# A change to a kernel

A Trainium2 kernel in Tile for eight cores. Each change is traced through the code before it is run; then its result is given, and at the end why.

## The reference

~~~python
import numpy as np
import jax
import jax.numpy as jnp
def _softmax(x, axis=-1):
    return jax.nn.softmax(x, axis=axis)
def _gelu(x):
    return jax.nn.gelu(x, approximate=True)
def _silu(x):
    return jax.nn.silu(x)
def _sigmoid(x):
    return jax.nn.sigmoid(x)
def _layernorm(x, axis=-1, eps=1e-05):
    m = jnp.mean(x, axis=axis, keepdims=True)
    v = jnp.var(x, axis=axis, keepdims=True)
    return (x - m) / jnp.sqrt(v + eps)
def _scatter_add(tgt, idx, src, axis=0):
    return tgt.at[idx].add(src)
def _segment_sum(src, seg, n):
    return jax.ops.segment_sum(src, seg, n)
kernel_name = 'mk_xattn_seq_d1_seqx_r4_71cd49'
def setup_float32(seed: int=0):
    np.random.seed(seed)
    _w = jnp.asarray
    def _rec_inputs():
        import jax
        import jax.numpy as jnp
        _rk = jax.random.key(0)
        x = -0.000125 + 0.9999 * jax.random.normal(jax.random.fold_in(_rk, 1), (16, 112, 512), jnp.float32)
        _lenS = 112 - jax.random.randint(jax.random.fold_in(_rk, 7), (16,), 0, max(1, 112 // 4) + 1, jnp.int32)
        _lenS2 = 375 - jax.random.randint(jax.random.fold_in(_rk, 8), (16,), 0, max(1, 375 // 4) + 1, jnp.int32)
        _ctx_1024P = jax.random.normal(jax.random.fold_in(_rk, 11), (16, 16, 256), jnp.float32)
        _ctx_1024c = jax.random.dirichlet(jax.random.fold_in(_rk, 511), 0.3 * jnp.ones((16,), jnp.float32), (16, 375))
        _ctx_1024t = jnp.einsum('bsk,bkd->bsd', _ctx_1024c, _ctx_1024P)
        _ctx_1024t = _ctx_1024t * jax.lax.rsqrt(jnp.mean(jnp.square(_ctx_1024t)) + 1e-12) * 0.953939
        ctx_1024 = 4.13588e-05 + 0.999923 * (_ctx_1024t + 0.3 * jax.random.normal(jax.random.fold_in(_rk, 611), (16, 375, 256), jnp.float32))
        return (x, ctx_1024)
    x, ctx_1024 = _rec_inputs()
    def _L0_xattn_setup():
        import jax, jax.numpy as jnp
        import numpy as np
        EPS = 1e-06
        def _rmsnorm(x, w):
            var = jnp.mean(jnp.square(x), axis=-1, keepdims=True)
            return x * jax.lax.rsqrt(var + EPS) * w
        key = jax.random.key(0)
        ks = jax.random.split(key, 6)
        B, N, M = (4, 1024, 512)
        d_model, memory_dim = (512, 256)
        hidden_states = jax.random.normal(ks[0], (B, N, d_model), dtype=jnp.float32)
        memory = jax.random.normal(ks[1], (B, M, memory_dim), dtype=jnp.float32)
        W_mem = jax.random.normal(ks[2], (d_model, memory_dim), dtype=jnp.float32) / np.sqrt(memory_dim)
        W_gate = jax.random.normal(ks[3], (d_model, 2 * d_model), dtype=jnp.float32) / np.sqrt(2 * d_model)
        b_gate = jax.random.normal(ks[4], (d_model,), dtype=jnp.float32) * 0.01
        norm_w = jnp.ones((d_model,), dtype=jnp.float32)
        return {'hidden_states': hidden_states, 'memory': memory, 'W_mem': W_mem, 'W_gate': W_gate, 'b_gate': b_gate, 'norm_w': norm_w}
    _L0_xattn_all = _L0_xattn_setup()
    _L0_xattn_in = {k: v for k, v in _L0_xattn_all.items() if k in ('W_mem', 'W_gate', 'b_gate', 'norm_w')}
    del _L0_xattn_all
    return {'x': x, 'ctx_1024': ctx_1024, 'L0_xattn_W_mem': _L0_xattn_in['W_mem'], 'L0_xattn_W_gate': _L0_xattn_in['W_gate'], 'L0_xattn_b_gate': _L0_xattn_in['b_gate'], 'L0_xattn_norm_w': _L0_xattn_in['norm_w']}
def reference_float32(x, ctx_1024, L0_xattn_W_mem, L0_xattn_W_gate, L0_xattn_b_gate, L0_xattn_norm_w):
    import jax
    import jax.numpy as jnp
    def _L0_xattn_ref(hidden_states, memory, W_mem, W_gate, b_gate, norm_w):
        import jax, jax.numpy as jnp
        import numpy as np
        EPS = 1e-06
        def _rmsnorm(x, w):
            var = jnp.mean(jnp.square(x), axis=-1, keepdims=True)
            return x * jax.lax.rsqrt(var + EPS) * w
        D = hidden_states.shape[-1]
        memory_proj = jnp.einsum('bme,de->bmd', memory, W_mem)
        scores = jnp.einsum('bnd,bmd->bnm', hidden_states, memory_proj) / jnp.sqrt(jnp.float32(D))
        attn = jax.nn.softmax(scores, axis=-1)
        memory_context = jnp.einsum('bnm,bmd->bnd', attn, memory_proj)
        gate_input = jnp.concatenate([hidden_states, memory_context], axis=-1)
        gate = jax.nn.sigmoid(jnp.einsum('bnf,df->bnd', gate_input, W_gate) + b_gate)
        fused = hidden_states + gate * memory_context
        return _rmsnorm(fused, norm_w)
    x = _L0_xattn_ref(x, ctx_1024, L0_xattn_W_mem, L0_xattn_W_gate, L0_xattn_b_gate, L0_xattn_norm_w)
    return x
_drawn_inputs = setup_float32
def setup_float32(seed=0):
    import zlib
    import numpy as np
    out = dict(_drawn_inputs(seed))
    spreads = {'L0_xattn_norm_w': (1.0, 0.2)}
    factors = {'L0_xattn_b_gate': 50.776}
    for name, (base, spread) in spreads.items():
        noise = np.random.default_rng([zlib.crc32(name.encode()), seed]).standard_normal(out[name].shape)
        drawn = base * np.exp(spread * noise) if base else spread * noise
        out[name] = jnp.asarray(drawn.astype(out[name].dtype))
    for name, factor in factors.items():
        out[name] = (out[name] * factor).astype(out[name].dtype)
    return out
def setup_inputs():
    return {k: jnp.asarray(v).astype(jnp.bfloat16) for k, v in setup_float32(0).items()}
def reference(**inputs):
    out = reference_float32(**{k: v.astype(jnp.float32) for k, v in inputs.items()})
    return jax.tree.map(lambda v: v.astype(jnp.bfloat16), out)
~~~

## The kernel

This version passes the check below.

~~~python
from concourse import mybir
from concourse.libnrt import (
    CoreAddress,
    get_dma_mask_from_physical,
    logical_to_physical_core_id,
)
AF = mybir.ActivationFunctionType
ALU = mybir.AluOpType
AX = mybir.AxisListType
BF = mybir.dt.bfloat16
F32 = mybir.dt.float32
I32 = mybir.dt.int32
SP = mybir.EngineType.SP
POOL = mybir.EngineType.Pool
PE = mybir.EngineType.PE
ACT = mybir.EngineType.Activation
DVE = mybir.EngineType.DVE
NB = 2
N = 112
D = 512
E = 256
M = 375
MP = 125
MT = 3
EPS = 1e-6
FS = D // 8
def input_shard_spec():
    axes = ("core_a", "core_b", "hbm")
    return {
        "x": (axes, None, None),
        "ctx_1024": (axes, None, None),
        "L0_xattn_W_gate": (axes, None),
    }
def kernel(tc, ins, outs):
    nc = tc.nc
    x, mem = ins["x"], ins["ctx_1024"]
    w, wg = ins["L0_xattn_W_mem"], ins["L0_xattn_W_gate"]
    bg, nw = ins["L0_xattn_b_gate"], ins["L0_xattn_norm_w"]
    out = outs[0]
    groups = [list(range(8))]
    with tc.sbuf_pool(name="sb", bufs=1) as sb, tc.psum_pool(name="ps", bufs=1) as ps:
        xn = [sb.tile([N, D], BF, name=f"xn{b}") for b in range(NB)]
        wn = [sb.tile([128, 2, E], BF, name=f"wn{i}") for i in range(2)]
        mn = [sb.tile([MP, MT, E], BF, name=f"mn{b}") for b in range(NB)]
        wgs = sb.tile([FS, 2 * D], BF, name="wgs")
        bgb = sb.tile([N, D], BF, name="bgb")
        nwb = sb.tile([N, D], BF, name="nwb")
        ident = sb.tile([128, 128], BF, name="ident")
        zer = sb.tile([128, D], BF, name="zer")
        epst = sb.tile([128, 1], F32, name="epst")
        mhalf = sb.tile([N, 1], F32, name="mhalf")
        junk = sb.tile([128, 1], F32, name="junk")
        nc.vector.memset(zer[:], 0.0)
        mv = mem.rearrange("b (p t) e -> p b t e", t=MT)
        wv = w.rearrange("(k p) e -> p k e", p=128)
        nc.sync.dma_start(out=xn[0][:], in_=x[0])
        nc.sync.dma_start(out=mn[0][:], in_=mv[:, 0])
        nc.sync.dma_start(out=wn[0][:], in_=wv[:, 0:2])
        nc.sync.dma_start(out=wn[1][:], in_=wv[:, 2:4])
        nc.sync.dma_start(out=wgs[:], in_=wg[:, :])
        nc.sync.dma_start(
            out=bgb[:], in_=bg.rearrange("(o f) -> o f", o=1).broadcast_to([N, D])
        )
        nc.sync.dma_start(out=xn[1][:], in_=x[1])
        nc.sync.dma_start(out=mn[1][:], in_=mv[:, 1])
        nc.sync.dma_start(
            out=nwb[:], in_=nw.rearrange("(o f) -> o f", o=1).broadcast_to([N, D])
        )
        nc.gpsimd.memset(ident[:], 1.0)
        nc.gpsimd.affine_select(
            out=ident[:], in_=ident[:], pattern=[[-1, 128]],
            compare_op=ALU.is_equal, fill=0.0, base=0, channel_multiplier=1,
        )
        nc.vector.memset(epst[:], EPS)
        nc.gpsimd.memset(mhalf[:], -0.5)
        recv = sb.tile([N, 7, NB, D], BF, name="recv")
        mine = [sb.tile([N, D], BF, name=f"mine{b}") for b in range(NB)]
        xT = [sb.tile([128, 4, N], BF, name=f"xT{b}") for b in range(NB)]
        qT = [sb.tile([128, 2, N], BF, name=f"qT{b}") for b in range(NB)]
        mT = [sb.tile([128, 2, M], BF, name=f"mT{b}") for b in range(NB)]
        wT = sb.tile([128, 2, D], BF, name="wT")
        w2T = sb.tile([128, 4, FS], BF, name="w2T")
        part1 = [sb.tile([128, 2, FS], BF, name=f"part1{i}") for i in range(2)]
        partg = sb.tile([128, 2, FS], BF, name="partg")
        full1 = [sb.tile([128, 8, 2, FS], BF, name=f"full1{i}") for i in range(2)]
        fullg = sb.tile([128, 8, 2, FS], BF, name="fullg")
        PT = [sb.tile([MP, MT, N], BF, name=f"PT{b}") for b in range(NB)]
        PTl = sb.tile([MP, N], BF, name="PTl")
        cT = [sb.tile([128, 2, N], BF, name=f"cT{b}") for b in range(NB)]
        def tp():
            return ps.tile([128, 1024], BF, name="tp", tag="tp", bufs=3)
        def mm(shape, name):
            return ps.tile(shape, F32, name=name, tag="mm", bufs=2)
        H = D // 2
        halves = (slice(0, H), slice(H, D))
        g0 = [ps.tile([N, D], F32, name=f"gt0{h}") for h in range(2)]
        g1 = ps.tile([N, D], F32, name="gt1")
        gt = (
            ((halves[0], g0[0][:, 0:H]), (halves[1], g0[1][:, 0:H])),
            ((halves[0], g1[:, 0:H]), (halves[1], g0[0][:, 0:H])),
        )
        def warm(b, n=D):
            nc.tensor.matmul(
                (g0[0], g1, g0[1])[b][:, 0:n], lhsT=zer[:, 0:N], rhs=zer[:, 0:n], start=True, stop=False,
                skip_group_check=True,
            )
        def x_tr(b):
            pt = tp()
            for k in range(4):
                nc.tensor.transpose(
                    pt[:, k * N : (k + 1) * N], xn[b][:, k * 128 : (k + 1) * 128],
                    ident[0:N, 0:N],
                )
            src = pt[:, 0 : 4 * N].rearrange("p (k n) -> p k n", k=4)
            if b == 0:
                for ks in (slice(0, 2), slice(2, 4)):
                    nc.vector.tensor_copy(out=xT[b][:, ks], in_=src[:, ks])
            else:
                nc.vector.tensor_copy(out=xT[b][:], in_=src)
        def q_mm(b):
            qp = (
                mm([128, 2, N], "qp") if b == 0
                else ps.tile([128, 2, N], F32, name="qq", tag="tp", bufs=3)
            )
            for i in range(2):
                for et in range(2):
                    for j in range(2):
                        k = 2 * i + j
                        nc.tensor.matmul(
                            qp[:, et, :], lhsT=wn[i][:, j, et * 128 : (et + 1) * 128],
                            rhs=xT[b][:, k], start=(k == 0 and et == 0),
                            stop=(k == 3 and et == 1), skip_group_check=True,
                        )
            if b == 0:
                nc.vector.tensor_scalar_mul(qT[b][:], qp[:], float(D) ** -0.5)
            else:
                nc.scalar.mul(qT[b][:], qp[:], float(D) ** -0.5)
        def m_tr(b):
            for ets in ((0,), (1,)) if b == 0 else ((0, 1),):
                pt = tp()
                for et in ets:
                    for t in range(MT):
                        nc.tensor.transpose(
                            pt[:, et * 384 + t * 128 : et * 384 + t * 128 + MP],
                            mn[b][:, t, et * 128 : (et + 1) * 128], ident[0:MP, 0:MP],
                        )
                lo, hi = ets[0], ets[-1] + 1
                dst = mT[b][:, lo:hi].rearrange("p e (t m) -> p e t m", t=MT)
                src = pt[:, 0:768].rearrange("p (e t m) -> p e t m", e=2, t=MT)
                yield lambda: nc.vector.tensor_copy(
                    out=dst, in_=src[:, lo:hi, :, 0:MP]
                )
        def w_tr(et):
            pt = tp()
            for k in range(4):
                nc.tensor.transpose(
                    pt[:, k * 128 : (k + 1) * 128],
                    wn[k // 2][:, k % 2, et * 128 : (et + 1) * 128], ident[:],
                )
            return lambda: nc.scalar.mul(wT[:, et, :], pt[:, 0:D], 0.5)
        def wg_tr():
            pt = tp()
            for c in range(8):
                nc.tensor.transpose(
                    pt[:, c * FS : (c + 1) * FS], wgs[:, c * 128 : (c + 1) * 128],
                    ident[0:FS, 0:FS],
                )
            src = pt[:, 0 : 8 * FS].rearrange("p (c f) -> p c f", c=8)
            for i in range(2):
                nc.scalar.copy(part1[i][:], src[:, 2 * i : 2 * i + 2])
            nc.scalar.copy(w2T[:], src[:, 4:8])
        def g_mm():
            gp = mm([128, 2, FS], "gp")
            for et in range(2):
                for k in range(4):
                    nc.tensor.matmul(
                        gp[:, et, :], lhsT=wn[k // 2][:, k % 2, et * 128 : (et + 1) * 128],
                        rhs=w2T[:, k, :], start=(k == 0), stop=(k == 3),
                    )
            nc.scalar.copy(partg[:], gp[:])
        sps, dgs, Ps = {}, {}, {}
        def s_mm(b):
            sps[b] = mm([N, M], "sp")
            for et in range(2):
                nc.tensor.matmul(
                    sps[b][:], lhsT=qT[b][:, et, :], rhs=mT[b][:, et, :],
                    start=(et == 0), stop=(et == 1),
                )
        nmx = [sb.tile([N, 1], F32, name=f"nmx{b}") for b in range(NB)]
        rs = [sb.tile([N, 1], F32, name=f"rs{b}") for b in range(NB)]
        ssum = [sb.tile([N, 1], F32, name=f"ssum{b}") for b in range(NB)]
        def smax(b):
            nc.vector.reduce_max(nmx[b][:], sps[b][:], axis=AX.X, negate=True)
        def sexp(b):
            Ps[b] = sb.tile([N, M], BF, name=f"P{b}")
            nc.scalar.activation(
                Ps[b][:], sps[b][:], AF.Exp, bias=nmx[b][:], scale=1.0,
                accum_out=ssum[b][:],
            )
        def sdiag(b):
            nc.vector.reciprocal(rs[b][:], ssum[b][:])
            dgs[b] = sb.tile([N, N], BF, name=f"dg{b}")
            nc.vector.tensor_scalar_mul(dgs[b][:], ident[0:N, 0:N], rs[b][:])
        def pt_of(b, t):
            return PTl[:] if (b, t) == (0, 2) else PT[b][:, t, :]
        def p_tr(b):
            pp = mm([MP, MT, N], "pp")
            last = ps.tile([MP, N], F32, name="pl", tag="tp", bufs=3) if b == 0 else None
            for t in range(MT):
                nc.tensor.matmul(
                    last[:] if (b, t) == (0, 2) else pp[:, t, :],
                    lhsT=Ps[b][:, t * MP : (t + 1) * MP], rhs=dgs[b][:],
                    start=True, stop=True,
                )
            if b == 0:
                nc.vector.tensor_copy(out=PT[b][:, 0:2], in_=pp[:, 0:2])
                nc.scalar.copy(PTl[:], last[:])
            else:
                nc.scalar.copy(PT[b][:], pp[:])
        def c_mm(b):
            for et in range(2):
                cp = (
                    mm([128, N], "cp") if et == 0
                    else ps.tile([128, N], F32, name="cq", tag="tp", bufs=3)
                )
                for t in range(MT):
                    nc.tensor.matmul(
                        cp[:], lhsT=mn[b][:, t, et * 128 : (et + 1) * 128],
                        rhs=pt_of(b, t), start=(t == 0), stop=(t == MT - 1),
                    )
                nc.scalar.copy(cT[b][:, et, :], cp[:])
        def bias(b, i=0):
            c, g = gt[b][i]
            if b != i:
                nc.vector.tensor_copy(out=g, in_=bgb[:, c])
            else:
                nc.scalar.copy(g, bgb[:, c])
        def gx_mm(b, ks=range(4), sel=(0, 1)):
            for k in ks:
                for c, g in (gt[b][i] for i in sel):
                    nc.tensor.matmul(
                        g, lhsT=xT[b][:, k, :],
                        rhs=full1[k // 2][:, c.start // FS : c.stop // FS, k % 2, :],
                        start=False, stop=False, skip_group_check=True,
                    )
        cxs = ([], [])
        def gate_mm(b, i):
            c, g = gt[b][i]
            for et in range(2):
                nc.tensor.matmul(
                    g, lhsT=cT[b][:, et, :],
                    rhs=fullg[:, c.start // FS : c.stop // FS, et, :],
                    start=False, stop=(et == 1), skip_group_check=True,
                )
        def cx_mm(b, i):
            cx = ps.tile([N, D], F32, name=f"cx{b}", tag="tp", bufs=3)[:, 0:H]
            cxs[b].append(cx)
            for et in range(2):
                nc.tensor.matmul(
                    cx, lhsT=cT[b][:, et, :], rhs=wT[:, et, halves[i]],
                    start=(et == 0), stop=(et == 1),
                )
        th = [sb.tile([N, D], BF, name=f"th{b}") for b in range(NB)]
        gc = [sb.tile([N, D], BF, name=f"gc{b}") for b in range(NB)]
        fu = [sb.tile([N, D], BF, name=f"fu{b}") for b in range(NB)]
        fw = [sb.tile([N, D], BF, name=f"fw{b}") for b in range(NB)]
        sq = [sb.tile([N, D], BF, name=f"sq{b}") for b in range(NB)]
        def tanh(b, i):
            nc.scalar.activation(th[b][:, halves[i]], gt[b][i][1], AF.Tanh, scale=0.5)
        def mix(b, i):
            h = halves[i]
            nc.vector.scalar_tensor_tensor(
                gc[b][:, h], th[b][:, h], 1.0, cxs[b][i], op0=ALU.add, op1=ALU.mult
            )
        def addx(b, i):
            h = halves[i]
            nc.vector.tensor_add(fu[b][:, h], gc[b][:, h], xn[b][:, h])
        ms = sb.tile([N, 1], F32, name="ms")
        rr0 = sb.tile([N, 1], F32, name="rr0")
        def norm_pool():
            nc.vector.tensor_tensor_reduce(
                sq[0][:], fu[0][:], fu[0][:], 1.0 / D, EPS, ALU.mult, ALU.add, ms[:],
            )
            nc.gpsimd.tensor_tensor(rr0[:], ms[:], mhalf[:], op=ALU.pow)
            nc.vector.tensor_mul(fw[0][:], fu[0][:], nwb[:])
        def last0():
            nc.vector.tensor_scalar_mul(mine[0][:], fw[0][:], rr0[:])
        def norm_act(b):
            ss = [sb.tile([N, 1], F32, name=f"ss{b}{i}") for i in range(2)]
            nc.scalar.activation(
                sq[b][:, halves[0]], fu[b][:, halves[0]], AF.Square,
                scale=float(D) ** -0.5, accum_out=ss[0][:],
            )
            nc.vector.tensor_tensor_reduce(
                sq[b][:, halves[1]], fu[b][:, halves[1]], fu[b][:, halves[1]],
                1.0 / D, EPS, ALU.mult, ALU.add, ss[1][:],
            )
            nc.vector.tensor_mul(fw[b][:], fu[b][:], nwb[:])
            rr = sb.tile([N, 1], F32, name=f"rr{b}")
            nc.scalar.activation(
                rr[:], ss[1][:], AF.Abs_reciprocal_sqrt, scale=1.0, bias=ss[0][:]
            )
            nc.vector.tensor_scalar_mul(mine[b][:], fw[b][:], rr[:])
        with tc.manual_schedule(engines={PE, ACT, DVE}):
            nc.scalar.activation(junk[:], epst[:], AF.Exp)
            for i in range(4):
                warm(i % 3)
            x_tr(0)
            warm(0, 256)
            for ev in m_tr(0):
                ev()
            q_mm(0)
            bias(0, 0)
            bias(0, 1)
            wg_tr()
            s_mm(0)
            smax(0)
            w_tr(0)()
            x_tr(1)
            (ev_m1,) = m_tr(1)
            sexp(0)
            ev_m1()
            g_mm()
            pieces = ((full1[0], part1[0]), (full1[1], part1[1]), (fullg, partg))
            with tc.collective(
                replica_groups=groups, shared_outs=[p[0][:] for p in pieces], sems=3
            ) as cg:
                for i, (dst, src) in enumerate(pieces):
                    cg.remote_dma_broadcast_einops(
                        dst[:].rearrange("p r c f -> p r (c f)"),
                        src[:].rearrange("p c f -> p (c f)"),
                        remote_sem=cg.sems[i], repeat="R p f -> S p R f",
                    )
                for i, (dst, src) in enumerate(pieces):
                    cg.wait_inc(cg.sems[i], 16, acquire=[dst[:]])
            q_mm(1)
            gx_mm(0, (0,))
            sdiag(0)
            ev_w1 = w_tr(1)
            p_tr(0)
            ev_w1()
            s_mm(1)
            smax(1)
            gx_mm(0, (1,))
            c_mm(0)
            bias(1, 0)
            sexp(1)
            gx_mm(0, (2, 3))
            gate_mm(0, 0)
            cx_mm(0, 0)
            gate_mm(0, 1)
            cx_mm(0, 1)
            tanh(0, 0)
            tanh(0, 1)
            sdiag(1)
            bias(1, 1)
            p_tr(1)
            gx_mm(1, sel=(0,))
            gx_mm(1, (0,), sel=(1,))
            c_mm(1)
            gx_mm(1, (1, 2, 3), sel=(1,))
            for i in range(2):
                gate_mm(1, i)
                cx_mm(1, i)
            for i in range(2):
                mix(0, i)
            for i in range(2):
                addx(0, i)
            for i in range(2):
                tanh(1, i)
            nc.scalar.activation(junk[:], epst[:], AF.Abs_reciprocal_sqrt)
            norm_pool()
            last0()
            for i in range(2):
                mix(1, i)
            for i in range(2):
                addx(1, i)
            norm_act(1)
        parts = (
            (range(1, 2), range(2, 5, 2), range(5, 7), range(3, 4), range(7, 8)),
            (range(1, 2), range(2, 5, 2), range(5, 7), range(3, 4), range(7, 8)),
        )
        base = (0, len(parts[0]))
        with tc.collective(
            replica_groups=groups, shared_outs=[recv[:]], sems=sum(map(len, parts))
        ) as cc:
            ov = out.rearrange("(r b) n d -> n r b d", b=NB)
            for arm in tc.SwitchCoreId([POOL, SP], n=128):
                rank = arm.logical % 8
                root = arm.logical - rank
                rp = logical_to_physical_core_id(root)
                addr = CoreAddress.from_physical(rp)
                def mask_of(r):
                    return get_dma_mask_from_physical(
                        logical_to_physical_core_id(root + r), rp
                    )
                if rank == 0:
                    cc.wait_entry_barrier(synchronizes=[recv[:]])
                    nc.sync.dma_start(out=ov[:, 0, 0], in_=mine[0][:])
                    for b in range(NB):
                        for g, part in enumerate(parts[b]):
                            rows = slice(part.start, part.stop, part.step)
                            slots = slice(part.start - 1, part.stop - 1, part.step)
                            if b == 0 and 7 in part:
                                nc.sync.dma_start(out=ov[:, 0, 1], in_=mine[1][:])
                            inc = sum(mask_of(r).bit_count() for r in part)
                            cc.wait_inc(
                                cc.sems[base[b] + g], inc,
                                acquire=[recv[:, slots, b, :]],
                            )
                            nc.sync.dma_start(
                                out=ov[:, rows, b], in_=recv[:, slots, b, :]
                            )
                else:
                    for b in range(NB):
                        g = [rank in part for part in parts[b]].index(True)
                        cc.remote_dma(
                            recv[:, rank - 1, b, :], mine[b][:],
                            remote_sem=cc.sems[base[b] + g],
                            pid=addr.pnc, routing_id=addr.rid,
                            dma_engine_mask=mask_of(rank),
                        )
~~~

## The check

Each version is built for the chip and then run in the instruction-level simulator with its race detector on. The run must end, and the outputs must be finite and agree with the reference within bounds. A version can fail by a data race, a semaphore race, a deadlock, NaN or inf, wrong values, a read of memory that it has not written, or a refusal by the build. The simulator fills memory that was never written with NaN and refuses most reads of bytes that still belong to an earlier tile. Tile gives a tile its slot at its first write; tiles of one tag take their slots in the order in which the code first writes them, while other ready work may be reordered; a deadlock over slots is found when the kernel is built.

## Change 1, to the kernel above

~~~diff
--- before.py
+++ after.py
@@ -63,9 +63,9 @@
         )
         nc.sync.dma_start(out=xn[1][:], in_=x[1])
         nc.sync.dma_start(out=mn[1][:], in_=mv[:, 1])
-        nc.sync.dma_start(
-            out=nwb[:], in_=nw.rearrange("(o f) -> o f", o=1).broadcast_to([N, D])
-        )
+        nwv = nw.rearrange("(o f) -> o f", o=1).broadcast_to([N, D])
+        for lo, hi in ((0, 40), (40, 80), (80, N)):
+            nc.sync.dma_start(out=nwb[lo:hi], in_=nwv[lo:hi])
         nc.gpsimd.memset(ident[:], 1.0)
         nc.gpsimd.affine_select(
             out=ident[:], in_=ident[:], pattern=[[-1, 128]],
@@ -97,7 +97,7 @@
         g1 = ps.tile([N, D], F32, name="gt1")
         gt = (
             ((halves[0], g0[0][:, 0:H]), (halves[1], g0[1][:, 0:H])),
-            ((halves[0], g1[:, 0:H]), (halves[1], g0[0][:, 0:H])),
+            ((halves[0], g1[:, 0:H]), (halves[1], g0[0][:, H:D])),
         )
         def warm(b, n=D):
             nc.tensor.matmul(
@@ -231,10 +231,12 @@
                 nc.scalar.copy(cT[b][:, et, :], cp[:])
         def bias(b, i=0):
             c, g = gt[b][i]
-            if b != i:
+            if b == i == 0:
+                nc.vector.tensor_copy(out=g0[0][:], in_=bgb[:])
+            elif b == 0:
+                nc.scalar.copy(g, bgb[:, c])
+            else:
                 nc.vector.tensor_copy(out=g, in_=bgb[:, c])
-            else:
-                nc.scalar.copy(g, bgb[:, c])
         def gx_mm(b, ks=range(4), sel=(0, 1)):
             for k in ks:
                 for c, g in (gt[b][i] for i in sel):
@@ -276,11 +278,20 @@
             h = halves[i]
             nc.vector.tensor_add(fu[b][:, h], gc[b][:, h], xn[b][:, h])
         ms = sb.tile([N, 1], F32, name="ms")
+        junkw = sb.tile([N, H], BF, name="junkw")
         rr0 = sb.tile([N, 1], F32, name="rr0")
+        ss00 = sb.tile([N, 1], F32, name="ss00")
+        def square0():
+            nc.scalar.activation(
+                junkw[:], fu[0][:, 0:H], AF.Square,
+                scale=float(D) ** -0.5, accum_out=ss00[:],
+            )
         def norm_pool():
             nc.vector.tensor_tensor_reduce(
-                sq[0][:], fu[0][:], fu[0][:], 1.0 / D, EPS, ALU.mult, ALU.add, ms[:],
-            )
+                sq[0][:, halves[1]], fu[0][:, halves[1]], fu[0][:, halves[1]],
+                1.0 / D, EPS, ALU.mult, ALU.add, ms[:],
+            )
+            nc.gpsimd.tensor_tensor(ms[:], ms[:], ss00[:], op=ALU.add)
             nc.gpsimd.tensor_tensor(rr0[:], ms[:], mhalf[:], op=ALU.pow)
             nc.vector.tensor_mul(fw[0][:], fu[0][:], nwb[:])
         def last0():
@@ -347,25 +358,26 @@
             sexp(1)
             gx_mm(0, (2, 3))
             gate_mm(0, 0)
+            gate_mm(0, 1)
             cx_mm(0, 0)
-            gate_mm(0, 1)
             cx_mm(0, 1)
             tanh(0, 0)
             tanh(0, 1)
             sdiag(1)
-            bias(1, 1)
             p_tr(1)
+            mix(0, 0)
+            mix(0, 1)
+            addx(0, 0)
+            square0()
+            addx(0, 1)
             gx_mm(1, sel=(0,))
             gx_mm(1, (0,), sel=(1,))
             c_mm(1)
             gx_mm(1, (1, 2, 3), sel=(1,))
             for i in range(2):
                 gate_mm(1, i)
+            for i in range(2):
                 cx_mm(1, i)
-            for i in range(2):
-                mix(0, i)
-            for i in range(2):
-                addx(0, i)
             for i in range(2):
                 tanh(1, i)
             nc.scalar.activation(junk[:], epst[:], AF.Abs_reciprocal_sqrt)
~~~

### Trace

1. Hunks in order.
 - Hunk 1: the `nwb` load becomes three DMAs over partitions 0:40, 40:80 and 80:112.
 - Hunk 2: `gt[1][1]` moves from `g0[0][:, 0:H]` to `g0[0][:, H:D]`, the second 1 KiB of the same PSUM bank.
 - Hunk 3: `bias(0, 0)` copies all 512 columns of `bgb` into `g0[0]` on VectorE. `bias(0, 1)` stays on ScalarE and `bias(1, 0)` on VectorE.
 - Hunk 4: new SBUF tiles `junkw` and `ss00`, and `square0` on ScalarE. `norm_pool` reduces only half 1 and adds `ss00` on GpSimd.
 - Hunk 5: `gate_mm(0, 1)` comes before `cx_mm(0, 0)`. `bias(1, 1)` is gone. `mix(0, *)`, `addx(0, *)` and `square0` come before `gx_mm(1)`. Batch 1's two `gate_mm` come before its two `cx_mm`.

2. Hunk 1: are all rows of `nwb` written? The ranges (0,40), (40,80), (80,112) cover 112 rows without a gap or overlap. The source view `nwv` is the same broadcast, sliced on dim 0. The destination slices step partitions in dim 0 only. The readers, `tensor_mul(fw[b][:], fu[b][:], nwb[:])`, read the whole tile, so Tile makes them depend on all three writers. This hunk is sound.

3. Hunks 2 and 3, the data: which bias columns reach `g0[0][:, H:D]`? `nc.vector.tensor_copy(out=g0[0][:], in_=bgb[:])` puts `bgb[:, 256:512]` in columns 256:512. `gt[1][1]` pairs `halves[1]` = 256:512 with that region, so the seed has the right column range. It is an fp32 write to PSUM of 512 × 4 = 2048 bytes, one bank, legal for VectorE. Batch 0's half 0 gets `bgb[:, 0:256]`, also right.

4. Hunks 2 and 3, the written-bits: will a matmul with `start=False` add onto that seed? The Trainium skill's PSUM page states that VectorE and ScalarE writes neither set nor clear the bits. A later matmul without the first flag adds where the bit is set and overwrites where it is clear. So the bits must come from an earlier matmul, here `warm`.
 The calls on PE in order are `for i in range(4): warm(i % 3)`, that is `warm(0)`, `warm(1)`, `warm(2)`, `warm(0)`, then `x_tr(0)`, then `warm(0, 256)`.
 - `(g0[0], g1, g0[1])[b]` maps 0 to `g0[0]`, 1 to `g1`, 2 to `g0[1]`.
 - `warm(0)` with n=512 and `start=True` clears `g0[0]`'s bank and sets bits on columns 0:512. The fourth call repeats that.
 - `warm(0, 256)` also has `start=True`, but its output is `[:, 0:256]`.

5. What does that last `warm(0, 256)` leave? The same PSUM page says the zero region of such a matmul is the whole 2 KiB bank × the quadrants written, whichever bytes it writes. M = 112 partitions, so ⌈112/32⌉ = 4 quadrants. Bits of all 512 columns are cleared, then bits are set on columns 0:256 only. Columns 256:512 end with their bits clear. `q_mm` depends on the same rule: its single `start=(k == 0 and et == 0)` must clear the bits for `et == 1` too.

6. Does any matmul between that call and `gx_mm(1, sel=(1,))` set bits on `g0[0][:, 256:512]`? Writers of `g0[0]` after the warm-up:
 - `gx_mm(0, ...)` with `sel=(0, 1)` writes `g0[0][:, 0:H]` and `g0[1][:, 0:H]`.
 - `gate_mm(0, 0)` writes `g0[0][:, 0:H]`.
 - `gate_mm(0, 1)` writes `g0[1][:, 0:H]`.
 None names columns 256:512, and bits are set per output column. `g0[0]` has a tag of its own, so no other tile shares the bank. The bits there are still clear when batch 1 arrives.

7. Batch 1, half 1, by hand. `gx_mm(1, (0,), sel=(1,))` has k=0, `start=False`, output `g0[0][:, 256:512]`, bits clear. It overwrites the bias with xT[1][:,0]ᵀ·full1 and sets the bits. k=1, 2, 3 add, and `gate_mm(1, 1)` adds twice. `tanh(1, 1)` then sees the gate logits without `b_gate[256:512]`. Before the change the region was columns 0:256, whose bits were set, and `bias(1, 1)` reseeded it after `tanh(0, 0)`.

8. Is the lost bias visible? `b_gate` is 0.01 × 50.776 ≈ 0.51 in standard deviation. A logit shift of 0.5 moves the sigmoid by up to about 0.12. That multiplies the memory context, of order some tenths, against an output of order 1. The error reaches a few hundredths, larger at the tails, in half the columns of batch 1 on each of the eight cores. The tolerance is not printed; such a systematic error is likely beyond it. All values stay finite.

9. Is there a bank conflict between `tanh(0, 0)` on ScalarE (columns 0:256) and batch 1's PE writes (256:512)? They share a bank and quadrants. Tile orders any same-bank pair of two engines within one tensor, so PE waits for the tanh read. The full-width copy of `bias(0, 0)` is ordered after `warm(0, 256)` and before `gx_mm(0, (0,))` by overlap.

10. Hunk 4: `square0` gives Σ(x/√D)² = Σx²/D over half 0 into `ss00`. The reduction gives Σx²/D + EPS over half 1 into `ms`. GpSimd adds both in SBUF and then raises to −0.5. Each partition stays on its own core, so the two Pool instructions need no cross-core data. `fu[0][:, 0:H]` is written by `addx(0, 0)` before `square0`. The value is right.

11. Hunk 5, slots: tag `tp` with 3 buffers carries cq0, cx00, cx01, cq1, cx10, cx11. cq1 needs cq0 freed by a ScalarE copy; cx10 needs `mix(0, 0)` and cx11 needs `mix(0, 1)`. Those wait on `tanh(0, *)` and `cx_mm(0, *)`, all earlier on their engines. ScalarE's `square0` waits on `addx(0, 0)`, which follows the mixes on VectorE, whose `sdiag(1)` needs only `sexp(1)`. No cycle is formed.

12. Weighing: the one fault found is certain on every schedule, because PE order is fixed under `manual_schedule`: the narrow `warm(0, 256)` leaves the bits of `g0[0][:, 256:512]` clear and the seeded bias is overwritten. No race, deadlock or refusal was found ahead of it. The forecast is finite but wrong values in batch 1's second half; the remaining doubt is the unprinted tolerance.

Verdict before the run: it gives wrong values (chance of passing: 6 in 100).

### Result

The version gave wrong values.

~~~text
AssertionError: relative error 2.582217e-02 > 2e-2
assert 0.025822167480889287 < 0.02
~~~

## Trying a fix

Steps 5 to 7 found this fault: the relative error 2.582217e-02 against the bound 2e-2 fits `b_gate[256:512]` lost in batch 1. The repair must leave the written-bits of `g0[0][:, 256:512]` set before the seed; widening the last `warm(0, 256)` does that and keeps the single bias copy.

~~~diff
--- before.py
+++ after.py
@@ -318,5 +318,5 @@
                 warm(i % 3)
             x_tr(0)
-            warm(0, 256)
+            warm(0)
             for ev in m_tr(0):
                 ev()
~~~

The last warm matmul on `g0[0]` now clears the bank's bits and sets them again on all 512 columns, so `gx_mm(1, (0,), sel=(1,))` adds onto the seed. `g1` and `g0[1]` were last warmed at full width, so neither has the same slip. No tile or slot changes, and the full-width copy in `bias(0, 0)` still waits for that matmul. What remains is a second value fault below the first, which seems unlikely. Chance of passing: 95 in 100.

The patched version passed the check.

The pass confirms that the full-width last warm matmul brings the values within the bound; the patched version was not run on a chip. The patch cures the fault and keeps the region `g0[0][:, H:D]` and the single bias copy. It gives up only the narrow width of that matmul. Sending the narrow one to `g1`, whose columns 256:512 are unused, would be another place to mend (not tried). The three-way `nwb` load and the reordering were not tested alone.

## Why change 1 failed

The rule that decides is the Trainium skill's on PSUM: a matmul with the first flag clears the bits of the whole bank over the quadrants it writes, and sets them only on its output's columns. The passing kernel also had `warm(0, 256)`, but used only columns 0:256 of `g0[0]`, which that call left set.

On a chip. The rule is measured on trn2, so a chip would lose the bias too (not run).

The trace in hindsight. The forecast and its cause were right, and steps 4 to 7 decided it. Recounted: 112 partitions give four quadrants, the warm order is 0, 1, 2, 0, and the `tp` order in step 11 gives each late tile the slot it names.

Step 1 is false in one point: `bias(0, 1)` does not stay on ScalarE. Before the change `if b != i:` put it on VectorE, and the new `elif b == 0:` moves it to ScalarE; the verdict does not turn on it. Steps 8 and 12 place the error in half of batch 1's columns only, but `norm_act(1)` scales each whole row by its mean square, so the other half shifts slightly too.

Step 8 left the unprinted tolerance open, and the message closes that. The patched version, with one call widened, supports the steps that found no fault in races, slots and the split `nwb` load, as far as the check goes.

To carry over. When an accumulator seeded by VectorE or ScalarE moves to other columns of a bank, find the last `start=True` matmul or PE transpose into that bank before the seed's group and check that its output, together with those of any later matmuls before the seed, covers those columns in every quadrant used; a bf16 transpose clears the bits of the bank too but sets none, so its own output does not count. A seed of zero does not need the bits.
